# A change to a kernel

A Trainium2 kernel in raw Bass. Each change is traced through the code before it is run; then its result is given, and at the end why.

## The inputs

From the reference program:

~~~python
kernel_name = 'mk_xattn_ffn_d2_seqx_r4_5add20'
~~~

The reference program's inputs, by name, type and shape:

~~~text
x: float32 [4, 512, 256]
ctx_1024: float32 [4, 512, 256]
L0_xattn_W_diff: float32 [256, 256]
L0_xattn_b_diff: float32 [256]
L0_xattn_ln_g: float32 [256]
L0_xattn_ln_b: float32 [256]
L0_xattn_W1: float32 [1024, 256]
L0_xattn_b1: float32 [1024]
L0_xattn_W2: float32 [256, 1024]
L0_xattn_b2: float32 [256]
L0_ffn_W_in: float32 [256, 256]
L0_ffn_b_in: float32 [256]
L0_ffn_W_gate: float32 [256, 8]
L0_ffn_b_gate: float32 [8]
L0_ffn_W1: float32 [8, 256, 1024]
L0_ffn_b1: float32 [8, 1024]
L0_ffn_W2: float32 [8, 1024, 256]
L0_ffn_b2: float32 [8, 256]
L0_ffn_W_out: float32 [256, 256]
L0_ffn_b_out: float32 [256]
L1_xattn_Wq: float32 [256, 256]
L1_xattn_bq: float32 [256]
L1_xattn_Wk: float32 [256, 256]
L1_xattn_bk: float32 [256]
L1_xattn_Wv: float32 [256, 256]
L1_xattn_bv: float32 [256]
L1_xattn_Wo: float32 [256, 256]
L1_xattn_bo: float32 [256]
L1_ffn_w_red: float32 [256, 16]
L1_ffn_wg: float32 [8, 16]
L1_ffn_W1: float32 [8, 256, 512]
L1_ffn_b1: float32 [8, 512]
L1_ffn_W2: float32 [8, 512, 256]
L1_ffn_b2: float32 [8, 256]
~~~

## The kernel

This version passes the check below. Parts that the changes do not touch are left out, as marked.

~~~python
import numpy as np
import concourse.bass as bass
from concourse import mybir
from contextlib import ExitStack
from itertools import islice
F32 = mybir.dt.float32
F32R = mybir.dt.float32r
F16 = mybir.dt.float16
I32 = mybir.dt.int32
U32 = mybir.dt.uint32
ALU = mybir.AluOpType
ACT = mybir.ActivationFunctionType
AX = mybir.AxisListType
NB, TB, P, D = 4, 4, 128, 256
NT = NB * TB
S = 512
E = 8
TOK = 256
SUB = TOK // P
N0 = (2 * NT * P + E * (TOK - 1)) // TOK
N1 = (NT * P + E * (TOK - 1)) // TOK
H0, H1 = 1024, 512
NH, HD = 16, 16
WS = 64.0
VS = 64.0
LNES = float(np.log(1024.0))
class Queue:
    def __init__(self, sem):
        self.sem, self.n, self.items = sem, 0, []
    def __call__(self, fn, *waits, inc=True):
        self.items.append((fn, flat(waits), inc))
        if inc:
            self.n += 1
            return (self.sem, self.n)
        return None
    def last(self):
        return (self.sem, self.n)
    def play(self, eng):
        seen = {}
        for fn, waits, inc in self.items:
            for sem, value in waits:
                if value > seen.get(sem.name, 0):
                    eng.wait_ge(sem, value)
                    seen[sem.name] = value
            made = fn(eng)
            if inc:
                made.then_inc(self.sem, 1)
def flat(waits):
    out = []
    for w in waits:
        if w is None:
            continue
        if isinstance(w, list):
            out += flat(w)
        else:
            out.append(w)
    return out
class Buf:
    def __init__(self, ap, rel=None):
        self.ap, self.rel = ap[(slice(None),) * len(ap.shape)], rel or []
class Ring:
    def __init__(self, aps):
        self.bufs, self.at = [Buf(a) for a in aps], 0
    def take(self):
        b = self.bufs[self.at % len(self.bufs)]
        self.at += 1
        return b
def build(nc, a, out, stop=4):
    ctx = ExitStack()
    with ctx:
        base = [nc.sbuf_base + (-nc.sbuf_base) % 64]
        names = [0]
        def at(off, shape, dt=F32):
            names[0] += 1
            return nc.alloc_sbuf_tensor_at(f"t{names[0]}", shape, dt, offset=off)
        def size(shape, dt):
            n = 2 if dt == F16 else 4
            for s in shape[1:]:
                n *= s
            return n + (-n) % 32
        class Zone:
            def __init__(self, start, length):
                self.start, self.end, self.at = start, start + length, start
            def __call__(self, *shape, dt=F32):
                t = at(self.at, list(shape), dt)
                self.at += size(shape, dt)
                assert self.at <= self.end, (shape, self.at - self.end)
                return t
            def reset(self):
                self.at = self.start
        class Zones:
            def __init__(self, *zones):
                self.zones = zones
            def __call__(self, *shape, dt=F32):
                n = size(shape, dt)
                for z in self.zones:
                    if z.at + n <= z.end:
                        return z(*shape, dt=dt)
                raise AssertionError(("no room", shape, [z.end - z.at for z in self.zones]))
        def sem(name):
            return ctx.enter_context(nc.semaphore(name))
        K = 1024
        b0 = base[0]
        PZ = Zone(b0, 40 * K)
        WA = Zone(PZ.end, 20 * K)
        SZ = Zone(WA.end, 19 * K)
        MZ = Zone(SZ.end, 128 * K)
        assert MZ.end <= nc.sbuf_usable_end, (MZ.end, nc.sbuf_usable_end)
        T = Queue(sem("s_pe"))
        V = Queue(sem("s_dve"))
        A = Queue(sem("s_act"))
        G = Queue(sem("s_pool"))
        Y = Queue(None)
        chans = {}
        def dma(q, name, o, i, *waits):
            if name not in chans:
                chans[name] = [sem("d_" + name), 0]
            c = chans[name]
            c[1] += 16
            s, v = c[0], c[1]
            q(lambda e: e.dma_start(o, i).then_inc(s, 16), *waits, inc=False)
            return (s, v)
        def everyone():
            return [T.last(), V.last(), A.last(), G.last()] + [(c[0], c[1]) for c in chans.values()]
        PB = [ctx.enter_context(nc.psum_tensor(f"pb{i}", [128, 1024], F32)) for i in range(4)]
        def banks(ids):
            return Ring([PB[i // 2][:, i % 2 * 512:i % 2 * 512 + 512] for i in ids])
        def pairs(ids):
            return Ring([PB[i][:, :] for i in ids])
        def held(rings, toks):
            for r in rings:
                for b in r.bufs:
                    b.rel = toks
        X = PZ(128, NT, D)
        ident = PZ(128, 128)
        identh = PZ(128, 128, dt=F16)
        bc_off = PZ.at
        bc = PZ(128, 7, D)
        bgate = PZ(128, E)
        Win_off = PZ.at
        Win = PZ(128, 2, D)
        bin_off = PZ.at
        bin_ = PZ(128, D)
        Wg = PZ(128, 2, E)
        Wout_off = PZ.at
        Wout = PZ(128, 2, D)
        Wqkv = PZ(128, 4, 2, D)
        wred = PZ(128, 2, 16)
        wg8 = PZ(8, 16)
        pp = PZ(128, 16)
        b1m = PZ(128, 64)
        U = PZ(128, 128)
        ones = PZ(128, 128)
        io8 = PZ(128, E)
        ioj = PZ(128, 32)
        W1T = WA(128, 2, H0)
        W2T = WA(128, 8, D)
        WdT = WA(128, 2, D)
        lng, lnb, bdiff, b2a, bout, bo, bv = (bc[:, i, :] for i in range(7))
        ld = {}
        ld["ident"] = dma(Y, "ident", ident[:, :], a["ident"])
        xv = a["x"].rearrange("b (t p) d -> b p t d", p=128)
        cv = a["ctx_1024"].rearrange("b (t p) d -> b p t d", p=128)
        tx = {}
        def load_x(b):
            tx[b] = dma(Y, f"x{b}", X[:, 4 * b:4 * b + 4, :], xv[b])
        def bcast(n):
            return a[n].partition_broadcast(128)
        def loads_p():
            dma(Y, "wp", pp[:, :], a["pp"])
            for i, n in enumerate(["L0_xattn_ln_g", "L0_xattn_ln_b", "L0_xattn_b_diff", "L0_xattn_b2", "L0_ffn_b_out",
                                   "L1_xattn_bo", "L1_xattn_bv"]):
                t = dma(Y, "wp", bc[:, i, :], bcast(n))
            return t
        def loads_a():
            dma(Y, "wa", WdT[:, :, :], a["WdT"])
            dma(Y, "wa", W1T[:, :, :], a["W1T"])
            return dma(Y, "wa", W2T[:, :, :], a["W2T"])
        def loads_b():
            dma(Y, "wb", Win[:, :, :], a["Win"])
            dma(Y, "wb", bin_[:, :], bcast("L0_ffn_b_in"))
            dma(Y, "wb", Wg[:, :, :], a["Wg"])
            dma(Y, "wb", bgate[:, :], bcast("L0_ffn_b_gate"))
            dma(Y, "wb", U[:, :], a["U"])
            dma(Y, "wb", io8[:, :], a["io8"])
            dma(Y, "wb", ioj[:, :], a["ioj"])
            dma(Y, "wb", Wout[:, :, :], a["Wout"])
            return dma(Y, "wb", b1m[:, :], a["b1m0"])
        t_oneset = V(lambda e: e.memset(ones[:, :], 1.0))
        t_idh = V(lambda e: e.tensor_copy(identh[:, :], ident[:, :]), ld["ident"])
        def vts(o, i, s1, s2, o0, o1, *w):
            return V(lambda e: e.tensor_scalar(o, i, s1, s2, o0, o1), *w)
        def vtt(o, x, y, op, *w, q=None):
            return (q or V)(lambda e: e.tensor_tensor(o, x, y, op), *w)
        def vstt(o, x, s, y, o0, o1, *w):
            return V(lambda e: e.scalar_tensor_tensor(out=o, in0=x, scalar=s, in1=y, op0=o0, op1=o1), *w)
        def vcopy(o, i, *w):
            return V(lambda e: e.tensor_copy(o, i), *w)
        def act(o, i, f, *w, bias=0.0, scale=1.0, accum=None):
            if accum is None:
                return A(lambda e: e.activation(o, i, f, bias=bias, scale=scale), *w)
            return A(lambda e: e.activation(o, i, f, bias=bias, scale=scale, accum_out=accum), *w)
        def acopy(o, i, *w):
            return act(o, i, ACT.Copy, *w)
        def mm(o, l, r, st, sp, *w, inc=False, skip=False):
            return T(lambda e: e.matmul(o, l, r, start=st, stop=sp, skip_group_check=skip), *w, inc=inc)
        def tr(o, i, idn, *w, inc=False):
            return T(lambda e: e.transpose(o, i, idn), *w, inc=inc)
        smalls = []
        def rsqrt(v, n, tmp, *w, parts=128):
            y, i1, t1, hv = (tmp[0:parts, k * n:(k + 1) * n] for k in range(4))
            c = V(lambda e: e.tensor_single_scalar(i1.bitcast(I32), v.bitcast(I32), 1, ALU.logical_shift_right), *w)
            vts(hv, v, -0.5, None, ALU.mult, ALU.bypass)
            c = V(lambda e: e.tensor_scalar(y.bitcast(I32), i1.bitcast(I32), -1.0, float(0x5f3759df), ALU.mult, ALU.add), c)
            for _ in range(3):
                c = vtt(t1, y, hv, ALU.mult, c)
                c = vtt(t1, t1, y, ALU.mult, c)
                c = vstt(y, t1, 1.5, y, ALU.add, ALU.mult, c)
            return y, c
        def ln_stats(tiles, zone, *w):
            n = len(tiles)
            st, mv, ve, tmp = zone(128, n, 6), zone(128, n, 2), zone(128, n), zone(128, 4 * n)
            for i, t in enumerate(tiles):
                wi = w[0][i] if isinstance(w[0], list) and len(w[0]) == n and len(w) == 1 else list(w)
                s = V(lambda e, i=i, t=t: e.bn_stats(st[:, i, :], t), wi)
            for i in range(n):
                g = V(lambda e, i=i: e.bn_aggr(mv[:, i, :], st[:, i, :]), s)
            c = vts(ve[:, :], mv[:, :, 1], 1e-5, None, ALU.add, ALU.bypass, g)
            y, c = rsqrt(ve[:, :], n, tmp[:, :], c)
            return [(mv[:, i, 0:1], y[:, i:i + 1]) for i in range(n)], c
        def weave(*gens):
            gens = [g for g in gens if g is not None]
            while gens:
                for g in list(gens):
                    if next(g, gens) is gens:
                        gens.remove(g)
        def beside(main, *sides, drain=True):
            due = [0.0] * len(sides)
            for _ in main:
                for i, (side, rate) in enumerate(sides):
                    due[i] += rate
                    while due[i] >= 1:
                        due[i] -= 1
                        next(side, None)
            for side, _ in sides:
                weave(side if drain else None)
        def pause(n):
            for _ in range(n):
                yield
        def chain(*gens):
            for g in gens:
                yield from g
        def keep(g, box):
            box += (yield from g)
        load_x(0)
        t_wc = dma(Y, "wc", Wqkv[:, 1:3, :, :], a["Wqkv"][:, 1:3])
        PS = Zone(PZ.at, PZ.end - PZ.at)
        ww, d01, pi_keep = PS(128, 3, NT), PS(128, NT), PS(128, 2, NT)
        tei_keep = [PS(1, N0) for _ in range(3)]
        LNZ = Zones(Zone(SZ.start + 16 * K, 3 * K), PS)
        CT = [Buf(MZ(128, 4, D + 1)) for _ in range(2)]
        TQ, TC, LQ, LC = (Buf(MZ(128, 4, D)) for _ in range(4))
        DT = [Buf(MZ(128, 2, S)) for _ in range(2)]
        LT = [Buf(MZ(128, 2, S)) for _ in range(2)]
        ET = [Buf(MZ(128, 4, S)) for _ in range(2)]
        UB = Ring([MZ(128, D)[:, :] for _ in range(2)])
        UT = Ring([MZ(128, 2, 128)[:, :, :] for _ in range(2)])
        XB = [Buf(MZ(128, 4, D))]
        stage = [MZ.at, MZ.at + 8 * K, MZ.at + 12 * K, MZ.at + 16 * K]
        UZ = [Buf(MZ(128, 4, D)) for _ in range(1)] * 2
        Q = [Buf(MZ(128, 4, D)) for _ in range(3)]
        HT = [Buf(MZ(128, 2, S)) for _ in range(2)]
        gt_at = MZ.at
        GT = Ring([MZ(128, S)[:, :] for _ in range(10)])
        FZ = Zone(MZ.at, MZ.end - MZ.at)
        bT, bS, bY = banks([0, 1]), banks([2, 3, 4]), banks([5, 6, 7])
        t_neg = [V(lambda e, c=c: e.memset(c.ap[:, :, D:D + 1], -1.0)) for c in CT]
        st = {}
        def transpose4(ring, tiles, evac, *w):
            k = ring.take()
            for i, t in enumerate(tiles):
                tok = tr(k.ap[:, i * 128:(i + 1) * 128], t, ident[:, :], k.rel, ld["ident"], *w, inc=i == len(tiles) - 1)
            tok = evac(k.ap, tok)
            k.rel = [tok]
            return tok
        def pre(b):
            ct, q = CT[b % 2], Q[b % 3]
            tc = dma(Y, f"c{b % 2}", ct.ap[:, :, 0:D], cv[b], ct.rel)
            sc, tk = ln_stats([X[:, 4 * b + t, :] for t in range(4)], LNZ, tx[b])
            for t in range(4):
                tq = vts(q.ap[:, t, :], X[:, 4 * b + t, :], *sc[t], ALU.subtract, ALU.mult, tk, q.rel)
            yield from pause(2)
            sums, r = LNZ(128, 8), LNZ(128, 24)
            for t in range(4):
                th = act(TC.ap[:, t, :], ct.ap[:, t, 0:D], ACT.Tanh, tc, TC.rel, accum=sums[:, 4 + t:5 + t])
            for t in range(4):
                th = act(TQ.ap[:, t, :], q.ap[:, t, :], ACT.Tanh, tq, TQ.rel, accum=sums[:, t:t + 1])
            yield from pause(3)
            c = vts(r[:, 0:8], sums[:, :], 0.499, 128.0 + 1e-8, ALU.mult, ALU.add, th)
            c = V(lambda e: e.reciprocal(r[:, 0:8], r[:, 0:8]), c)
            vts(r[:, 8:16], r[:, 0:8], 0.499, None, ALU.mult, ALU.bypass, c)
            c = vts(r[:, 16:24], r[:, 0:8], 0.5, None, ALU.mult, ALU.bypass, c)
            yield
            for src, dst, o in ((TQ, LQ, 0), (TC, LC, 4)):
                for t in range(4):
                    tl = act(dst.ap[:, t, :], src.ap[:, t, :], ACT.Ln, c, dst.rel,
                             scale=r[:, 8 + o + t:9 + o + t], bias=r[:, 16 + o + t:17 + o + t])
            yield from pause(3)
            for src, o in ((TQ, 0), (TC, 4)):
                for t in range(4):
                    tp = vts(src.ap[:, t, :], src.ap[:, t, :], r[:, 8 + o + t:9 + o + t], r[:, 16 + o + t:17 + o + t],
                             ALU.mult, ALU.add, tl)
            tr_ = vtt(LQ.ap[:, :, :], LQ.ap[:, :, :], LC.ap[:, :, :], ALU.subtract, tl, q=G)
            td = vtt(TQ.ap[:, :, :], TQ.ap[:, :, :], TC.ap[:, :, :], ALU.subtract, tp)
            TC.rel, LC.rel = [td], [tr_]
            yield from pause(3)
            for c in range(2):
                e1 = transpose4(bT, [TQ.ap[:, t, c * 128:(c + 1) * 128] for t in range(4)],
                                lambda k, tok, c=c: acopy(DT[b % 2].ap[:, c, :], k, tok, DT[b % 2].rel), td)
                yield
            TQ.rel = [T.last()]
            tqb = vtt(q.ap[:, :, :], q.ap[:, :, :], bdiff.unsqueeze(1).to_broadcast([128, 4, D]), ALU.add, t_wp, th, tq, q=G)
            txb = vtt(X[:, 4 * b:4 * b + 4, :], X[:, 4 * b:4 * b + 4, :], lnb.unsqueeze(1).to_broadcast([128, 4, D]),
                      ALU.add, t_wp, tq, q=G)
            for c in range(2):
                e2 = transpose4(bT, [LQ.ap[:, t, c * 128:(c + 1) * 128] for t in range(4)],
                                lambda k, tok, c=c: acopy(LT[b % 2].ap[:, c, :], k, tok, LT[b % 2].rel), tr_)
                yield
            LQ.rel = [T.last()]
            st[b] = dict(tc=tc, e=[e1, e2], tqb=tqb, txb=txb)
        def s_exp(b):
            s = st[b]
            for mc in range(4):
                k = bS.take()
                for c in range(2):
                    tok = mm(k.ap, LT[b % 2].ap[:, c, mc * 128:(mc + 1) * 128], DT[b % 2].ap[:, c, :], c == 0, c == 1,
                             s["e"], k.rel, inc=c == 1)
                te = act(ET[b % 2].ap[:, mc, :], k.ap, ACT.Exp, tok, ET[b % 2].rel, scale=-1.0 / 16)
                k.rel = [te]
                yield
            DT[b % 2].rel = LT[b % 2].rel = [tok]
            s["te"] = te
        def rest(b):
            s, ct, q = st[b], CT[b % 2], Q[b % 3]
            rinv = LNZ(128, 4)
            tf, us = [], []
            for t in range(4):
                k = bY.take()
                for mc in range(4):
                    tok = mm(k.ap[:, 0:D + 1], ET[b % 2].ap[:, mc, t * 128:(t + 1) * 128], ct.ap[:, mc, :], mc == 0, mc == 3,
                             s["te"], s["tc"], t_neg, k.rel, inc=mc == 3)
                u = UB.take()
                c = V(lambda e, k=k, t=t: e.reciprocal(rinv[:, t:t + 1], k.ap[:, D:D + 1]), tok)
                c = vstt(u.ap, k.ap[:, 0:D], rinv[:, t:t + 1], ct.ap[:, t, 0:D], ALU.mult, ALU.add, c, u.rel)
                k.rel = [c]
                us.append((u, c))
                if t % 2 == 1:
                    yield
                    for tt in (t - 1, t):
                        u, c = us[tt]
                        kt = bT.take()
                        for cc in range(2):
                            tok = tr(kt.ap[:, cc * 128:(cc + 1) * 128], u.ap[:, cc * 128:(cc + 1) * 128], ident[:, :], c,
                                     kt.rel, inc=cc == 1)
                        u.rel = [tok]
                        ut = UT.take()
                        ev = acopy(ut.ap, kt.ap[:, 0:256].rearrange("p (c n) -> p c n", c=2), tok, ut.rel)
                        kt.rel = [ev]
                        ky = bY.take()
                        for cc in range(2):
                            tok = mm(ky.ap[:, 0:D], ut.ap[:, cc, :], WdT[:, cc, :], cc == 0, cc == 1, ev, t_wa, ky.rel,
                                     inc=cc == 1)
                        ut.rel = [tok]
                        f = vtt(q.ap[:, tt, :], ky.ap[:, 0:D], q.ap[:, tt, :], ALU.add, tok, s["tqb"])
                        ky.rel = [f]
                        tf.append(f)
                        yield
            ET[b % 2].rel = [tok]
            ct.rel = [T.last(), V.last()]
            sc, tk = ln_stats([q.ap[:, t, :] for t in range(4)], LNZ, tf)
            z = UZ[b % 2]
            for t in range(4):
                tz = vts(z.ap[:, t, :], q.ap[:, t, :], *sc[t], ALU.subtract, ALU.mult, tk, z.rel)
            tfb = vtt(q.ap[:, :, :], q.ap[:, :, :], b2a.unsqueeze(1).to_broadcast([128, 4, D]), ALU.add, tz, q=G)
            yield
            for c in range(2):
                eh = transpose4(bT, [z.ap[:, t, c * 128:(c + 1) * 128] for t in range(4)],
                                lambda k, tok, c=c: vts(HT[b % 2].ap[:, c, :], k, pp[:, c:c + 1], pp[:, 2 + c:3 + c],
                                                        ALU.mult, ALU.add, tok, HT[b % 2].rel), tz)
            z.rel = [T.last()]
            s["eh"], s["tfb"] = eh, tfb
            yield
        def mlp(b):
            s, q = st[b], Q[b % 3]
            gts = []
            for hc in range(8):
                k, g = bS.take(), GT.take()
                for c in range(2):
                    tok = mm(k.ap, W1T[:, c, hc * 128:(hc + 1) * 128], HT[b % 2].ap[:, c, :], c == 0, c == 1, s["eh"],
                             k.rel, inc=c == 1)
                tg = act(g.ap, k.ap, ACT.Gelu, tok, g.rel, bias=pp[:, 4 + hc:5 + hc])
                k.rel = [tg]
                gts.append((g, tg))
                yield
            HT[b % 2].rel = [tok]
            to = []
            for t in range(4):
                k = bY.take()
                for hc in range(8):
                    g, tg = gts[hc]
                    tok = mm(k.ap[:, 0:D], g.ap[:, t * 128:(t + 1) * 128], W2T[:, hc, :], hc == 0, hc == 7, tg, k.rel,
                             inc=hc == 7)
                    if t == 3:
                        g.rel = [(T.sem, T.n + (hc < 7))]
                o = vtt(q.ap[:, t, :], k.ap[:, 0:D], q.ap[:, t, :], ALU.add, tok, s["tfb"])
                k.rel = [o]
                to.append(o)
                yield
            sc, tk = ln_stats([q.ap[:, t, :] for t in range(4)], LNZ, to)
            z = XB[0]
            for t in range(4):
                tz = vstt(z.ap[:, t, :], q.ap[:, t, :], sc[t][0], lng, ALU.subtract, ALU.mult, tk, z.rel)
            q.rel = [tz]
            s["x1"] = []
            for t in range(4):
                tx1 = vstt(X[:, 4 * b + t, :], z.ap[:, t, :], sc[t][1], X[:, 4 * b + t, :], ALU.mult, ALU.add, tz, s["txb"])
                s["x1"].append(tx1)
            z.rel = [tx1]
            yield
        kd = nc.dram_tensor("kd", (NB, 2, 128, 2, S), F32, kind="Internal").ap()
        qd = nc.dram_tensor("qd", (NB, 2, 128, 2, S), F32, kind="Internal").ap()
        md = nc.dram_tensor("md", (NB, NH, S), F32, kind="Internal").ap()
        vd = nc.dram_tensor("vd", (NB, 128, 4, NH, 64), F16, kind="Internal").ap()
        tkd, tvd = {}, {}
        def project(ring, hl, src, wi, bi, c, *w):
            k = ring.take()
            for kk in range(2):
                tok = mm(k.ap, Wqkv[:, wi, kk, c * 128:(c + 1) * 128], src[:, kk, :], kk == 0, kk == 1, *w, k.rel, t_wc if wi == 1 else t_wd,
                         inc=kk == 1)
            hi = hl.ap[:, 0, :]
            th = act(hi, k.ap, ACT.Identity, tok, hl.rel, t_wp, bias=pp[:, bi + c:bi + c + 1])
            tl = vstt(hl.ap[:, 1, :], k.ap, pp[:, bi + c:bi + c + 1], hi.bitcast(F32), ALU.add, ALU.subtract, th, hl.rel)
            k.rel = [tl]
            return th, tl
        ctts = {}
        def kv_load(b):
            ct = KVC.take()
            ctts[b] = ct, dma(Y, f"ctt{b % 2}", ct.ap, a["ctxT"][b], ct.rel)
        def kv(b):
            ct, tct = ctts[b]
            for c in range(2):
                hl = KHL.take()
                th, tl = project(bS, hl, ct.ap, 1, 14, c, tct)
                tw = dma(G, f"kw{c}", kd[b].rearrange("q p c n -> p q c n")[:, :, c, :], hl.ap.bitcast(F32), th, tl)
                tkd[b] = tkd.get(b, []) + [tw]
                hl.rel = [tw]
                yield
            for t in range(4):
                k, f = bY.take(), VF.take()
                for kk in range(2):
                    tok = mm(k.ap[:, 0:D], ct.ap[:, kk, t * 128:(t + 1) * 128], Wqkv[:, 2, kk, :], kk == 0, kk == 1,
                             tct, k.rel, t_wc, inc=kk == 1)
                c = vstt(f.ap, k.ap[:, 0:D], VS, bv64[:, :], ALU.mult, ALU.add, tok, t_bv, f.rel)
                k.rel = [c]
                fv = f.ap.rearrange("p (h d) -> p h d", d=16)
                th = acopy(VAB.ap[:, t, :, 0:16], fv, c, VAB.rel, t_va)
                tl = vtt(VAB.ap[:, t, :, 32:48], fv, VAB.ap[:, t, :, 0:16], ALU.subtract, th)
                f.rel = [tl]
                yield
            ct.rel = [tok]
            if b + 2 < NB:
                kv_load(b + 2)
            tvd[b] = dma(G, f"vw{b}", vd[b], VAB.ap, tl)
            VAB.rel = [tvd[b]]
        gz = Zone(gt_at, 28 * K)
        KVC = Ring([gz(128, 2, S) for _ in range(2)])
        KHL = Ring([gz(128, 2, S, dt=F32R) for _ in range(2)])
        VAB = Buf(gz(128, 4, NH, 64, dt=F16))
        VF = Ring([gz(128, D) for _ in range(2)])
        bv64 = gz(128, D)
        t_wp = loads_p()
        t_bv = vts(bv64[:, :], bv, VS, None, ALU.mult, ALU.bypass, t_wp)
        t0 = V(lambda e: e.memset(VAB.ap[:, :, :, 16:64], 0.0))
        t_va = V(lambda e: e.memset(VAB.ap[:, :, :, 16:17], VS), t0)
        def finish():
            ov = out.rearrange("b (t p) d -> p (b t) d", p=128)
            t = dma(Y, "out", ov, X[:, :, :], everyone())
            Y(lambda e: e.wait_ge(*t), inc=False)
        def emit():
            block = ctx.enter_context(nc.Block())
            @block.sync
            def _(eng):
                Y.play(eng)
            @block.gpsimd
            def _(eng):
                G.play(eng)
            @block.scalar
            def _(eng):
                A.play(eng)
            @block.vector
            def _(eng):
                V.play(eng)
            @block.tensor
            def _(eng):
                T.play(eng)
        buf0 = nc.dram_tensor("buf0", (N0 * TOK, 2 * D), F16, kind="Internal").ap()
        obuf0 = nc.dram_tensor("obuf0", (N0 * TOK, D), F32, kind="Internal").ap()
        buf1 = nc.dram_tensor("buf1", (N1 * TOK, 2 * D), F16, kind="Internal").ap()
        obuf1 = nc.dram_tensor("obuf1", (N1 * TOK, D), F32, kind="Internal").ap()
        def zero_rows(buf, n):
            return dma(Y, buf.tensor.name, buf.rearrange("(j p) d -> p j d", p=128),
                       zt[:, :].unsqueeze(1).to_broadcast([128, n * SUB, 2 * D]), t_zt, T.last())
        class Weights:
            def __init__(self, zone, e1, e2):
                self.w1h, self.w1l = zone(128, e1, dt=F16), zone(128, e1, dt=F16)
                self.w2h, self.w2l = zone(128, e2, dt=F16), zone(128, e2, dt=F16)
                self.t1, self.t2 = [], []
        CH = 1024
        QR, R0, RATE0 = 2, 1.2, 1.55
        SP, MP = (1.4, 1.4), 5
        def split_weights(src, hi, lo, n, ring, tag, *w, late=()):
            toks, ahead, r = [], [], [slice(i * CH, (i + 1) * CH) for i in range(n // CH)]
            def fetch(i):
                s = ring.take()
                ahead.append((s, dma(Y, f"{tag}{ring.at % len(ring.bufs)}", s.ap, src[:, r[i]], s.rel, *w)))
            for i in range(len(ring.bufs)):
                fetch(i)
            yield
            for i in range(len(r)):
                s, td = ahead.pop(0)
                th = act(hi[:, r[i]], s.ap, ACT.Copy, td, *w, *late, scale=WS)
                yield
                tl = vstt(lo[:, r[i]], s.ap, WS, hi[:, r[i]], ALU.mult, ALU.subtract, th, td, *w, *late)
                s.rel = [tl]
                toks = [tl]
                if i + len(ring.bufs) < len(r):
                    fetch(i + len(ring.bufs))
                yield
            return toks
        def routing(ns, idx, nt_max, zone, *w):
            O = [zone(128, NT, E) for _ in range(ns)]
            M = O[0] if ns == 1 else zone(128, NT, E)
            C = [zone(128, NT, E) for _ in range(2)]
            tot, tmp = zone(128, NT, E), zone(128, NT, E)
            sm, smi, cmp, tef = zone(128, 6, E), zone(128, E), zone(1, nt_max, E), zone(1, nt_max)
            tei = [zone(1, nt_max) for _ in range(3)]
            pf, pi = zone(128, ns, NT), zone(128, ns, NT)
            io = io8[:, :].unsqueeze(1).to_broadcast([128, NT, E])
            for s in range(ns):
                c = vtt(O[s][:, :, :], io, idx[:, s, :].unsqueeze(2).to_broadcast([128, NT, E]), ALU.is_equal, *w)
            if ns == 2:
                c = vtt(M[:, :, :], O[0][:, :, :], O[1][:, :, :], ALU.add, c)
            m2 = M[:, :, :].rearrange("p t e -> p (t e)")
            k1, k2 = bY.take(), bY.take()
            mm(k1.ap[:, 0:128], U[:, :], m2, True, True, c, k1.rel, *w)
            tp = mm(k2.ap[:, 0:128], ones[:, :], m2, True, True, k2.rel, t_oneset, inc=True)
            c = vcopy(tot[:, :, :], k2.ap[:, 0:128].rearrange("p (t e) -> p t e", e=E), tp)
            k2.rel = [c]
            cur = tot
            for i, sh in enumerate((1, 2, 4, 8)):
                nx = C[i % 2]
                vcopy(nx[:, 0:sh, :], cur[:, 0:sh, :], c)
                c = vtt(nx[:, sh:, :], cur[:, sh:, :], cur[:, 0:NT - sh, :], ALU.add, c)
                cur = nx
            V(lambda e: e.tensor_scalar(smi[:, :].bitcast(I32), cur[:, NT - 1, :], float(TOK - 1), None, ALU.add, ALU.bypass), c)
            c = V.last()
            c = V(lambda e: e.tensor_single_scalar(smi[:, :].bitcast(I32), smi[:, :].bitcast(I32), 8, ALU.logical_shift_right), c)
            c = vcopy(sm[:, 0, :], smi[:, :].bitcast(I32), c)
            p = 0
            for i, sh in enumerate((1, 2, 4)):
                vcopy(sm[:, i + 1, 0:sh], sm[:, p, 0:sh], c)
                c = vtt(sm[:, i + 1, sh:], sm[:, p, sh:], sm[:, p, 0:E - sh], ALU.add, c)
                p = i + 1
            vtt(sm[:, 4, :], sm[:, 3, :], sm[:, 0, :], ALU.subtract, c)
            ce = vtt(cmp[:, :, :], sm[0:1, 3, :].unsqueeze(1).to_broadcast([1, nt_max, E]),
                     ioj[0:1, 0:nt_max].unsqueeze(2).to_broadcast([1, nt_max, E]), ALU.is_le, c)
            ce = V(lambda e: e.tensor_reduce(tef[:, :], cmp[:, :, :], AX.X, ALU.add), ce)
            return O, M, C, cur, tot, tmp, sm, k1, ce, tef, tei, pf, pi, c
        def positions(ns, r, hc):
            O, M, C, cur, tot, tmp, sm, k1, ce, tef, tei, pf, pi, c = r
            n2 = 2 * hc * 128
# ... lines 582 to 595 left out
        def scatter(buf, rows, pi, ns, tag, *w):
            for t in range(NT):
                for s in range(ns):
                    name = tag
                    chans.setdefault(name, [sem("d_" + name) if name not in chans else chans[name][0], 0])
                    ch = chans[name]
                    ch[1] += 16
                    G(lambda e, t=t, s=s, ch=ch: e.indirect_dma_start(
                        out=buf, out_offset=bass.IndirectOffsetOnAxis(ap=pi[:, s, t:t + 1].bitcast(U32), axis=0),
                        in_=rows[:, t, :], in_offset=None).then_inc(ch[0], 16), *w, inc=False)
            return (ch[0], ch[1])
        def experts(zone, buf, obuf, n, HC, W, func, b1m, b2m, tei, tag, *w, deep=False):
# ... lines 608 to 619 left out
            regs = {}
            def reg(q, key, src, top):
                def go(e):
                    regs[key] = e.value_load(src, min_val=0, max_val=top)
                q(go, *w, inc=False)
            fetched = []
            def fetch(j):
                if j < n:
                    x = xr.take()
                    fetched.append((x, dma(Y, f"{tag}x{xr.at % 2}", x.ap, bv_[j], x.rel, *w)))
# ... lines 630 to 694 left out
            tout, mids = [], None
            fetch(0)
            fetch(1)
            nxt = load(0)
            for j in range(n):
                fetch(j + 2)
                cur = up(j, *nxt)
                if j + 1 < n:
                    nxt = load(j + 1)
                if deep and mids is not None:
                    tout = tout[-1:] + down(j - 1, mids)
                mids = cur
# ... lines 707 to 711 left out
        def gather(obuf, pi, s, t, dst, name, *w):
            chans.setdefault(name, [sem("d_" + name) if name not in chans else chans[name][0], 0])
            ch = chans[name]
            ch[1] += 16
            G(lambda e: e.indirect_dma_start(
                out=dst, out_offset=None, in_=obuf,
                in_offset=bass.IndirectOffsetOnAxis(ap=pi[:, s, t:t + 1].bitcast(U32), axis=0)).then_inc(ch[0], 16),
                *w, inc=False)
            return (ch[0], ch[1])
        W0 = Weights(Zone(MZ.start, 128 * K), E * 2 * H0, E * 2 * H0)
        HL = at(SZ.start, [128, NT, 2 * D], F16)
        rz = Zone(FZ.at, 8 * K)
        XN = HF = Buf(FZ(128, 4, D))
        XT_ = HT_ = Buf(FZ(128, 4, D))
        SR = Ring([FZ(128, CH) for _ in range(2)] + [at(o, [128, CH]) for o in stage])
        zt = FZ(128, 2 * D, dt=F16)
        t_zt = V(lambda e: e.memset(zt[:, :], 0.0))
        lgz, top, idxu = FZ(128, NT, E), FZ(128, NT, 8), FZ(128, NT, 8)
        b2m0 = at(WA.start, [128, E * D])
        SRW = Ring([at(WA.start + 8 * K + 4 * K * i, [128, CH]) for i in range(3)])
        def moe_pre(b):
            sc, tk = ln_stats([X[:, 4 * b + t, :] for t in range(4)], FZ, st[b]["x1"])
            for t in range(4):
                c = vts(XN.ap[:, t, :], X[:, 4 * b + t, :], *sc[t], ALU.subtract, ALU.mult, tk, XN.rel)
            yield from pause(MP)
            xt4 = XT_.ap[:, :, :].rearrange("p a n -> p (a n)").rearrange("p (c n) -> p c n", c=2)
            for c2 in range(2):
                ev = transpose4(bT, [XN.ap[:, t, c2 * 128:(c2 + 1) * 128] for t in range(4)],
                                lambda k, tok: acopy(xt4[:, c2, :], k, tok, XT_.rel), c)
            XN.rel = [T.last()]
            yield from pause(2)
            for t in range(4):
                k = bY.take()
                for c2 in range(2):
                    tok = mm(k.ap[:, 0:D], xt4[:, c2, t * 128:(t + 1) * 128], Win[:, c2, :], c2 == 0, c2 == 1, ev, t_wb,
                             k.rel, inc=c2 == 1)
                th = vtt(HF.ap[:, t, :], k.ap[:, 0:D], bin_[:, :], ALU.add, tok, HF.rel, t_wb)
                k.rel = [th]
                if t % 2:
                    yield
            XT_.rel = [tok]
            hs = HL[:, 4 * b:4 * b + 4, :]
            tc_ = acopy(hs[:, :, 0:D], HF.ap[:, :, :], th)
            ht4 = HT_.ap[:, :, :].rearrange("p a n -> p (a n)").rearrange("p (c n) -> p c n", c=2)
            for c2 in range(2):
                ev = transpose4(bT, [HF.ap[:, t, c2 * 128:(c2 + 1) * 128] for t in range(4)],
                                lambda k, tok: acopy(ht4[:, c2, :], k, tok, HT_.rel), th)
            tl = vtt(hs[:, :, D:2 * D], HF.ap[:, :, :], hs[:, :, 0:D], ALU.subtract, tc_, q=G)
            HF.rel = [T.last(), tl]
            yield from pause(2)
            k = bY.take()
            for t in range(4):
                for c2 in range(2):
                    tok = mm(k.ap[:, t * E:(t + 1) * E], ht4[:, c2, t * 128:(t + 1) * 128], Wg[:, c2, :], c2 == 0, c2 == 1,
                             ev, t_wb, k.rel, inc=c2 == 1)
            HT_.rel = [tok]
            lg = lgz[:, 4 * b:4 * b + 4, :]
            c = vtt(lg, k.ap[:, 0:4 * E].rearrange("p (t e) -> p t e", e=E), bgate[:, :].unsqueeze(1).to_broadcast([128, 4, E]),
                    ALU.add, tok)
            k.rel = [c]
            for t in range(4):
                tt = 4 * b + t
                cm = V(lambda e, tt=tt: e.max(top[:, tt, :], lgz[:, tt, :]), c)
            for t in range(4):
                tt = 4 * b + t
                ci = V(lambda e, tt=tt: e.max_index(idxu[:, tt, :].bitcast(U32), top[:, tt, :], lgz[:, tt, :]), cm)
            st[b]["i"], st[b]["hl"] = ci, tl
            yield
        kvs = chain(*[kv(b) for b in range(NB)])
        def head(b):
            yield from pre(b)
            yield from s_exp(b)
        h0 = head(0)
        kv_load(0)
        next(h0)
        kv_load(1)
        load_x(1)
        t_wa = loads_a()
        load_x(2)
        load_x(3)
        t_wd = dma(Y, "wd", Wqkv[:, ::3, :, :], a["Wqkv"][:, ::3])
        t_wb = loads_b()
        beside(h0, (kvs, 1.0), drain=False)
        for b in range(NB):
            weave(head(b + 1) if b + 1 < NB else None, rest(b), mlp(b - 1) if b else kvs, moe_pre(b - 2) if b >= 2 else None)
            if b == 0:
                done = [*tkd[NB - 1], tvd[NB - 1], T.last(), V.last(), A.last()]
                held((GT,), done)
                XN.rel = XT_.rel = done
            if b == 2:
                tzero0 = zero_rows(buf0, N0)
                tzero1 = zero_rows(buf1, N1)
        free = [T.last(), V.last(), A.last(), G.last()]
        held((SR,), free)
        sp1 = keep(split_weights(a["w1m0"], W0.w1h, W0.w1l, E * 2 * H0, SR, "wm", free), W0.t1)
        beside(mlp(NB - 1), (moe_pre(NB - 2), 1.0), (sp1, SP[0]), drain=False)
        if stop == 1:
            finish()
            emit()
            return
        free = [T.last(), V.last(), A.last(), G.last()]
        tb2 = dma(Y, "b2m0", b2m0[:, :], a["L0_ffn_b2"].rearrange("e d -> (e d)").partition_broadcast(128), free)
        sp2w = list(free)
        sp2 = keep(split_weights(a["w2m0"], W0.w2h, W0.w2l, E * 2 * H0, SRW, "wp", free, late=sp2w), W0.t2)
        beside(moe_pre(NB - 1), (sp1, SP[1]), drain=False)
        cis, hls = [st[b]["i"] for b in range(NB)], [st[b]["hl"] for b in range(NB)]
        idxf = rz(128, 2, NT)
        c = vcopy(idxf[:, :, :], idxu[:, :, 0:2].bitcast(U32).rearrange("p t s -> p s t"), cis, hls)
        c1 = vtt(d01[:, :], top[:, :, 1], top[:, :, 0], ALU.subtract, cis)
        c1 = act(d01[:, :], d01[:, :], ACT.Exp, c1)
        c1 = vts(ww[:, 2, :], d01[:, :], 1.0, None, ALU.add, ALU.bypass, c1)
        c1 = V(lambda e: e.reciprocal(ww[:, 0, :], ww[:, 2, :]), c1)
        tw = vtt(ww[:, 1, :], d01[:, :], ww[:, 0, :], ALU.mult, c1)
# ... lines 825 to 829 left out
        txo = [vtt(X[:, 4 * b:4 * b + 4, :], X[:, 4 * b:4 * b + 4, :], bout.unsqueeze(1).to_broadcast([128, 4, D]),
                   ALU.add, cis, q=G) for b in range(NB)]
        weave(sp1)
        sp2w += [*W0.t1, tpos, te0, tw, tzero0, tzero1]
        weave(sp2)
        ez = Zones(Zone(SZ.start, 16 * K), Zone(WA.start + 8 * K, 12 * K), Zone(SZ.start + 16 * K, 3 * K))
        te0 = experts(ez, buf0, obuf0, N0, 8, W0, ACT.Relu, b1m, b2m0, tei0, "e0", tsc, te0, tb2, t_wb, W0.t2)
        bar = everyone()
        cz = Zones(Zone(WA.start, 18 * K), Zone(SZ.start, 16 * K))
        GB = Ring([at(MZ.start + 64 * K + 2 * K * i, [128, 2, D]) for i in range(NT)])
        MO = Ring([cz(128, 4, D) for _ in range(2)])
        MT = Ring([cz(128, 2, S) for _ in range(2)])
# ... lines 842 to 882 left out
        def norms(bs):
            sc, tk = ln_stats([X[:, 4 * b + t, :] for b in bs for t in range(4)], LZ, [t for b in bs for t in st[b]["x2"]])
            shift = LZ(128, len(sc))
            for i, (m, r) in enumerate(sc):
                ts = vstt(shift[:, i:i + 1], m, -1.0, r, ALU.mult, ALU.mult, tk)
            for i, b in enumerate(bs):
                st3[b]["ln"] = sc[4 * i:4 * i + 4], shift[:, 4 * i:4 * i + 4], ts
# ... lines 890 to 938 left out
        def load_v(b):
            st3[b]["v"] = dma(Y, f"va{b % 2}", VA[b % 2].ap, vd[b], tvd[b], VA[b % 2].rel)
            yield
        def maxima(b, ahead=None):
            s, mx = st3[b], MXB[b % 2]
            for half in range(2):
# ... lines 945 to 967 left out
        LAG, RATE, GAP = 4, 1.1, 3
        def attend(b, share):
            s, va = st3[b], VA[b % 2]
            cxv = CX.ap.rearrange("p a n -> p (a n)").rearrange("p (t h d) -> p t h d", t=4, h=NH)
            pend, late, box = [], [], {"n": 0}
            def av(j, h, kp, eh, el, th, tl):
                if kp == 0:
                    box["ko", j] = bO[j].take()
# ... lines 976 to 991 left out
            def norm(at, g, o, ev):
# ... lines 993 to 1003 left out
                return vtt(dst, dst, tm.ap, ALU.add, c1, c2)
            def split(n, e32, eh, el, t32, th, h, kp):
                if th is None:
                    th = vcopy(eh.ap, e32.ap, t32, eh.rel)
                tl = vtt(el.ap, e32.ap, eh.ap, ALU.subtract, th, t32, el.rel, q=V if n % 8 in share[1] else G)
                e32.rel = [tl]
                pend.append((h % 2, h, kp, eh, el, th, tl))
# ... lines 1011 to 1047 left out
            s["tail"] = tail(b, pend, late, av, norm, ring)
        def tail(b, pend, late, av, norm, ring):
            s = st3[b]
            while pend:
# ... lines 1052 to 1077 left out
        QS = [MZ(128, 8, S, dt=F32R) for _ in range(2)]
        KS = [MZ(128, NH, S, dt=F32R) for _ in range(2)]
        VA = [Buf(MZ(128, 4, NH, 64, dt=F16), bar) for _ in range(2)]
        EZ = Zones(Zone(WA.start, 18 * K), Zone(SZ.start, 16 * K))
        E32 = Ring([EZ(128, 2, S) for _ in range(3)])
        EH = Ring([EZ(128, 2, S, dt=F16) for _ in range(LAG + 2)])
        EL = Ring([EZ(128, 2, S, dt=F16) for _ in range(LAG + 1)])
        LZ = Zone(bin_off, K)
        MT_off, QHL_off, CX_off = WA.start + 18 * K, MZ.at, MZ.at + 4 * K
        QHL = [Buf(MZ(128, 2, S, dt=F32R), bar)]
        CX = Buf(MZ(128, 4, D), bar)
        QHL.append(Buf(at(MZ.at, [128, 2, S], F32R), bar))
        XN_ = Buf(MZ(128, 4, D), bar)
        XTR = Ring([MZ(128, 2, S) for _ in range(1)])
        MT_ = Buf(at(MT_off, [128, S], F32R), bar)
        AZ = Zone(SZ.start + 16 * K, 3 * K)
        MXB = [AZ(128, 4, NH) for _ in range(2)]
        RC, RD = Ring([AZ(128, 4, 2, 1) for _ in range(2)]), Ring([AZ(128, 4, 2, 16) for _ in range(2)])
        ebias, zero = AZ(128, 1), AZ(128, 32)
        OS = Ring([at(Win_off, [128, S]), at(Wout_off, [128, S])])
# ... lines 1098 to 1100 left out
        tz = V(lambda e: e.memset(MT_.ap[32:33, :].bitcast(F32), 0.0), bar)
        t1row = V(lambda e: e.memset(MT_.ap[64:65, :].bitcast(F32), 1.0), bar)
        t_ln = V(lambda e: e.memset(ebias[:, :], LNES), bar)
        def clear(i, q, *w):
            qrel[i, 0] = qrel[i, 1] = [q(lambda e: e.memset(QS[i][:, :, :].bitcast(F32), 0.0), *w)]
            t0 = acopy(KS[i][:, :, :].rearrange("p h (a n) -> p (h a) n", n=32), zero[:, :].unsqueeze(1).to_broadcast([128, NH * 16, 32]), tz0, *w)
            for j in range(2):
                t0_ = dma(Y, f"one{i}", KS[i][64 * j + 48:64 * j + 49, :, :].bitcast(F32).rearrange(
                    "o (p j) n -> o p j n", j=2)[:, :, j, :],
                    MT_.ap[64:65, :].bitcast(F32).unsqueeze(1).to_broadcast([1, 8, S]), t0, t1row)
            krel[i, 0] = krel[i, 1] = [t0_]
            load_qk(i, "k")
            weave(load_v(i))
# ... lines 1114 to 1117 left out
        def load_half(b, half):
            load_qk(b, "q", half)
            load_qk(b, "k", half)
# ... lines 1121 to 1129 left out
        clear(1, G, [b.rel for b in GB.bufs])
        m0 = maxima(0)
        weave(islice(m0, 33))
        def second_q():
            yield from qprep(1)
            load_qk(1, "q")
        EZ1 = Zones(Zone(WA.start, 18 * K), Zone(SZ.start, 16 * K))
        KS_off, VA_off = MZ.start + 32 * K, MZ.start + 96 * K
        BZ = Zone(bc_off, 5 * K)
# ... lines 1139 to 1144 left out
        WZ = Zone(KS_off, 64 * K)
# ... lines 1146 to 1201 left out
        def gates(bs):
            for b in bs:
                yield from gate(b)
        def up_weights():
            SR1.bufs[0].rel = SR1.bufs[1].rel = VA[0].rel
            yield from keep(split_weights(a["w1m1"], W1.w1h, W1.w1l, E * 2 * H1, SR1, "wn", bar3), W1.t1)
        bO = [Ring([PB[0][64 * j:64 * j + 64, 512:1024]]) for j in range(2)]
        bM, bS = banks([2, 3]), pairs([2, 3])
# ... lines 1210 to 1237 left out
        for _ in range(LAG):
# ... lines 1239 to 1256 left out
        GB = Ring([at(MZ.start + 16 * K + K * i, [128, D]) for i in range(NT)])
# ... lines 1258 to 1270 left out
    def kmaj(w, k):
        return c(w.reshape(k, 128, w.shape[-1]).transpose(1, 0, 2))
    def heads(w):
        return w.reshape(-1, 4, 2, 2, 16).transpose(0, 2, 3, 4, 1).reshape(w.shape)
# ... lines 1275 to 1285 left out
    pp = np.zeros((128, 16), f)
# ... lines 1287 to 1308 left out
def kernel(**inputs):
    import concourse.bacc as bacc
    from concourse.bass_utils import run_bass_kernel_spmd
    arrays = layouts({n: np.asarray(x) for n, x in inputs.items()})
    nc = bacc.Bacc("TRN2", target_bir_lowering=False, num_devices=1)
    aps = {n: nc.dram_tensor("in_" + n, x.shape, mybir.dt.from_np(x.dtype), kind="ExternalInput").ap()
           for n, x in arrays.items()}
    out = nc.dram_tensor("out_0", (NB, S, D), F32, kind="ExternalOutput").ap()
    build(nc, aps, out)
    r = run_bass_kernel_spmd(nc, [{"in_" + n: x for n, x in arrays.items()}], core_ids=[0])
    return r.results[0]["out_0"]
~~~

## The check

Each version is built for the chip and then run in the instruction-level simulator with its race detector on. The run must end, and the outputs must be finite and agree with the reference within bounds. A version can fail by a data race, a semaphore race, a deadlock, NaN or inf, wrong values, a read of memory that it has not written, or a refusal by the build. The simulator fills memory that was never written with NaN and refuses most reads of bytes that still belong to an earlier tile.

## Change 1, to the kernel above

~~~diff
--- before.py
+++ after.py
@@ -153,8 +153,8 @@
         ones = PZ(128, 128)
         io8 = PZ(128, E)
         ioj = PZ(128, 32)
-        W1T = WA(128, 2, H0)
-        W2T = WA(128, 8, D)
+        W1x = [WA(128, 2 * H0, dt=F16) for _ in range(2)]
+        W2x = [WA(128, 8 * D, dt=F16) for _ in range(2)]
         WdT = WA(128, 2, D)
         lng, lnb, bdiff, b2a, bout, bo, bv = (bc[:, i, :] for i in range(7))
         ld = {}
@@ -173,9 +173,7 @@
                 t = dma(Y, "wp", bc[:, i, :], bcast(n))
             return t
         def loads_a():
-            dma(Y, "wa", WdT[:, :, :], a["WdT"])
-            dma(Y, "wa", W1T[:, :, :], a["W1T"])
-            return dma(Y, "wa", W2T[:, :, :], a["W2T"])
+            return dma(Y, "wa", WdT[:, :, :], a["WdT"])
         def loads_b():
             dma(Y, "wb", Win[:, :, :], a["Win"])
             dma(Y, "wb", bin_[:, :], bcast("L0_ffn_b_in"))
@@ -269,9 +267,10 @@
         stage = [MZ.at, MZ.at + 8 * K, MZ.at + 12 * K, MZ.at + 16 * K]
         UZ = [Buf(MZ(128, 4, D)) for _ in range(1)] * 2
         Q = [Buf(MZ(128, 4, D)) for _ in range(3)]
-        HT = [Buf(MZ(128, 2, S)) for _ in range(2)]
+        HT = [Buf(MZ(128, 2, 2, S, dt=F16)) for _ in range(2)]
         gt_at = MZ.at
-        GT = Ring([MZ(128, S)[:, :] for _ in range(10)])
+        G32 = Ring([MZ(128, S)[:, :] for _ in range(2)])
+        GT = Ring([MZ(128, 2, S, dt=F16) for _ in range(8)])
         FZ = Zone(MZ.at, MZ.end - MZ.at)
         bT, bS, bY = banks([0, 1]), banks([2, 3, 4]), banks([5, 6, 7])
         t_neg = [V(lambda e, c=c: e.memset(c.ap[:, :, D:D + 1], -1.0)) for c in CT]
@@ -385,22 +384,34 @@
             yield
             for c in range(2):
                 eh = transpose4(bT, [z.ap[:, t, c * 128:(c + 1) * 128] for t in range(4)],
-                                lambda k, tok, c=c: vts(HT[b % 2].ap[:, c, :], k, pp[:, c:c + 1], pp[:, 2 + c:3 + c],
-                                                        ALU.mult, ALU.add, tok, HT[b % 2].rel), tz)
-            z.rel = [T.last()]
-            s["eh"], s["tfb"] = eh, tfb
+                                lambda k, tok, c=c: vts(z.ap[:, :, c * 128:(c + 1) * 128], k.rearrange("p (t n) -> p t n", t=4),
+                                                        pp[:, c:c + 1], pp[:, 2 + c:3 + c], ALU.mult, ALU.add, tok), tz)
+            ht = HT[b % 2]
+            zc = z.ap.rearrange("p t (c n) -> p c t n", c=2)
+            hi, lo = (ht.ap[:, i, :, :].rearrange("p c (t n) -> p c t n", t=4) for i in range(2))
+            for c in range(2):
+                th = acopy(hi[:, c], zc[:, c], eh, ht.rel)
+            for c in range(2):
+                tl = vtt(lo[:, c], zc[:, c], hi[:, c], ALU.subtract, th, eh, ht.rel, q=G)
+            z.rel = [tl]
+            s["eh"], s["tfb"] = [th, tl], tfb
             yield
         def mlp(b):
             s, q = st[b], Q[b % 3]
             gts = []
             for hc in range(8):
-                k, g = bS.take(), GT.take()
-                for c in range(2):
-                    tok = mm(k.ap, W1T[:, c, hc * 128:(hc + 1) * 128], HT[b % 2].ap[:, c, :], c == 0, c == 1, s["eh"],
-                             k.rel, inc=c == 1)
-                tg = act(g.ap, k.ap, ACT.Gelu, tok, g.rel, bias=pp[:, 4 + hc:5 + hc])
+                k, g32, g = bS.take(), G32.take(), GT.take()
+                seq = [(W1x[w], i, c) for w, i in ((0, 0), (1, 0), (0, 1)) for c in range(2)]
+                for n, (w, i, c) in enumerate(seq):
+                    off = c * H0 + hc * 128
+                    tok = mm(k.ap, w[:, off:off + 128], HT[b % 2].ap[:, i, c, :], n == 0, n == 5, s["eh"], t_w1,
+                             k.rel, inc=n == 5)
+                tg = act(g32.ap, k.ap, ACT.Gelu, tok, g32.rel, bias=pp[:, 4 + hc:5 + hc], scale=1.0 / WS)
                 k.rel = [tg]
-                gts.append((g, tg))
+                th = vcopy(g.ap[:, 0, :], g32.ap, tg, g.rel)
+                tl = vtt(g.ap[:, 1, :], g32.ap, g.ap[:, 0, :], ALU.subtract, th, tg, g.rel, q=G)
+                g32.rel = [tl]
+                gts.append((g, [th, tl]))
                 yield
             HT[b % 2].rel = [tok]
             to = []
@@ -408,11 +419,12 @@
                 k = bY.take()
                 for hc in range(8):
                     g, tg = gts[hc]
-                    tok = mm(k.ap[:, 0:D], g.ap[:, t * 128:(t + 1) * 128], W2T[:, hc, :], hc == 0, hc == 7, tg, k.rel,
-                             inc=hc == 7)
+                    for n, (i, w) in enumerate(((0, 0), (0, 1), (1, 0))):
+                        tok = mm(k.ap[:, 0:D], g.ap[:, i, t * 128:(t + 1) * 128], W2x[w][:, hc * D:(hc + 1) * D],
+                                 hc == 0 and n == 0, hc == 7 and n == 2, tg, t_w2, k.rel, inc=hc == 7 and n == 2)
                     if t == 3:
                         g.rel = [(T.sem, T.n + (hc < 7))]
-                o = vtt(q.ap[:, t, :], k.ap[:, 0:D], q.ap[:, t, :], ALU.add, tok, s["tfb"])
+                o = vstt(q.ap[:, t, :], k.ap[:, 0:D], 1.0 / WS, q.ap[:, t, :], ALU.mult, ALU.add, tok, s["tfb"])
                 k.rel = [o]
                 to.append(o)
                 yield
@@ -472,6 +484,26 @@
                 kv_load(b + 2)
             tvd[b] = dma(G, f"vw{b}", vd[b], VAB.ap, tl)
             VAB.rel = [tvd[b]]
+        CH = 1024
+        def split_weights(src, hi, lo, n, ring, tag, *w, late=()):
+            toks, ahead, r = [], [], [slice(i * CH, (i + 1) * CH) for i in range(n // CH)]
+            def fetch(i):
+                s = ring.take()
+                ahead.append((s, dma(Y, f"{tag}{ring.at % len(ring.bufs)}", s.ap, src[:, r[i]], s.rel, *w)))
+            for i in range(min(len(ring.bufs), len(r))):
+                fetch(i)
+            yield
+            for i in range(len(r)):
+                s, td = ahead.pop(0)
+                th = act(hi[:, r[i]], s.ap, ACT.Copy, td, *w, *late, scale=WS)
+                yield
+                tl = vstt(lo[:, r[i]], s.ap, WS, hi[:, r[i]], ALU.mult, ALU.subtract, th, td, *w, *late)
+                s.rel = [tl]
+                toks = [tl]
+                if i + len(ring.bufs) < len(r):
+                    fetch(i + len(ring.bufs))
+                yield
+            return toks
         gz = Zone(gt_at, 28 * K)
         KVC = Ring([gz(128, 2, S) for _ in range(2)])
         KHL = Ring([gz(128, 2, S, dt=F32R) for _ in range(2)])
@@ -515,28 +547,8 @@
                 self.w1h, self.w1l = zone(128, e1, dt=F16), zone(128, e1, dt=F16)
                 self.w2h, self.w2l = zone(128, e2, dt=F16), zone(128, e2, dt=F16)
                 self.t1, self.t2 = [], []
-        CH = 1024
-        QR, R0, RATE0 = 2, 1.2, 1.55
+        QR, R0, RATE0 = 3, 1.3, 1.6
         SP, MP = (1.4, 1.4), 5
-        def split_weights(src, hi, lo, n, ring, tag, *w, late=()):
-            toks, ahead, r = [], [], [slice(i * CH, (i + 1) * CH) for i in range(n // CH)]
-            def fetch(i):
-                s = ring.take()
-                ahead.append((s, dma(Y, f"{tag}{ring.at % len(ring.bufs)}", s.ap, src[:, r[i]], s.rel, *w)))
-            for i in range(len(ring.bufs)):
-                fetch(i)
-            yield
-            for i in range(len(r)):
-                s, td = ahead.pop(0)
-                th = act(hi[:, r[i]], s.ap, ACT.Copy, td, *w, *late, scale=WS)
-                yield
-                tl = vstt(lo[:, r[i]], s.ap, WS, hi[:, r[i]], ALU.mult, ALU.subtract, th, td, *w, *late)
-                s.rel = [tl]
-                toks = [tl]
-                if i + len(ring.bufs) < len(r):
-                    fetch(i + len(ring.bufs))
-                yield
-            return toks
         def routing(ns, idx, nt_max, zone, *w):
             O = [zone(128, NT, E) for _ in range(ns)]
             M = O[0] if ns == 1 else zone(128, NT, E)
@@ -781,6 +793,11 @@
         def head(b):
             yield from pre(b)
             yield from s_exp(b)
+        t_w1, t_w2 = [], []
+        SR0 = Ring([at(gz.at + 4 * K * i, [128, CH]) for i in range(3)])
+        assert gz.at + 12 * K <= MZ.end
+        sp0 = chain(keep(split_weights(a["W1T"].rearrange("p c n -> p (c n)"), *W1x, 2 * H0, SR0, "wa1"), t_w1),
+                    keep(split_weights(a["W2T"].rearrange("p c n -> p (c n)"), *W2x, 8 * D, SR0, "wa2"), t_w2))
         h0 = head(0)
         kv_load(0)
         next(h0)
@@ -790,13 +807,14 @@
         load_x(2)
         load_x(3)
         t_wd = dma(Y, "wd", Wqkv[:, ::3, :, :], a["Wqkv"][:, ::3])
+        next(sp0)
         t_wb = loads_b()
         beside(h0, (kvs, 1.0), drain=False)
         for b in range(NB):
-            weave(head(b + 1) if b + 1 < NB else None, rest(b), mlp(b - 1) if b else kvs, moe_pre(b - 2) if b >= 2 else None)
+            weave(head(b + 1) if b + 1 < NB else None, rest(b), mlp(b - 1) if b else kvs, None if b else sp0, moe_pre(b - 2) if b >= 2 else None)
             if b == 0:
                 done = [*tkd[NB - 1], tvd[NB - 1], T.last(), V.last(), A.last()]
-                held((GT,), done)
+                held((GT, G32), done)
                 XN.rel = XT_.rel = done
             if b == 2:
                 tzero0 = zero_rows(buf0, N0)
~~~

### Trace

1. The hunks in order.
   - W1T and W2T (8 KiB each) become `W1x` and `W2x`, two fp16 tiles of 4 KiB each. WA still holds 18 of 20 KiB.
   - `loads_a` keeps only WdT.
   - HT becomes (2,2,S) fp16. The 10 GT buffers become 2 in G32 and 8 fp16 pairs in GT.
   - `rest` writes the affine result into z, then splits it into HT.
   - `mlp` uses three fp16 products per contraction piece, with WS scaling undone.
   - `split_weights` and `CH` move up, and the prefetch becomes `min(len(ring.bufs), len(r))`.
   - QR, R0 and RATE0 change.
   - New names are t_w1, t_w2, SR0 (three 4 KiB buffers at `gz.at`) and sp0. `next(sp0)` is added, sp0 joins the weave at b=0, and `held` covers G32.

2. Sizes. HT is 2·2·512·2 = 4096 B, as before. G32 2·2048 plus GT 8·2048 is 20480 B, equal to the former 10·2048. So FZ still starts at gt_at+20480.
   MZ before gt_at in bytes: CT 8256, TQ/TC/LQ/LC 16384, DT 8192, LT 8192, ET 16384, UB 2048, UT 2048, XB 4096, UZ 4096, Q 12288, HT 8192. The sum is 90176, which leaves 40896 of 131072.
   gz takes KVC 8192, KHL 8192, VAB 8192, VF 2048, bv64 1024 = 27648. SR0 ends at 27648+12288 = 39936, so the assert holds.

3. `rest`: is z overwritten while still being read? The affine for c writes columns c·128.. of z after `tok` of the transposes that read those columns. The c=1 transposes read the other half. acopy waits `eh`, the last Vector instruction, and the Pool subtraction waits `th` and `eh`. `z.rel = [tl]` follows both readers, since tl waits th. Pool touches only SBUF here. Closed.

4. `mlp` arithmetic. `W1x` holds 64·W1 as hi and lo. The sequence is hi·hi, lo·hi, hi·lo over two c, with start at n=0 and stop at n=5. Gelu takes `scale=1.0 / WS`. In the second product start is hc=0,n=0 and stop is hc=7,n=2, and the `vstt` multiplies by 1/64. Each matmul pairs fp16 with fp16. Values are sound.
   G32 reuse: `g32.rel = [tl]`, and tl waits th, so both readers are covered.

5. t_w1 and t_w2: are the lists filled when `mlp` reads them? `keep` fills them when sp0 ends, and the weave at b=0 drains sp0. mlp(0) is built at b=1. The last tl on Vector follows every earlier tl, and each tl waited for its own ScalarE copy. Closed.

6. SR0 trips. W1: n=2048, CH=1024, so two chunks, and `min(3, 2)` takes buffers 0 and 1. W2: two chunks, and the ring pointer is at 2, so the fetches use buffer 2 and then buffer 0. Buffer 0 waits its tl. DMA channels are wa11, wa12, wa20, wa21, one increment each.

7. What else owns the bytes gt_at+27648..39936? FZ gives XN at 20480, XT_ at 24576, SR's two buffers at 28672 and 32768, zt at 36864..37888, then lgz, top, idxu to 39424, then the statistics.
   - XT_ overlaps buffer 0, but `XN.rel = XT_.rel = done` holds V.last and A.last, taken after sp0.
   - SR waits `free`.
   - lgz, top, idxu and the statistics are written by Vector only from b=2. By then Vector has waited for later tokens of its own (`st[0]["x1"]`, at the start of `moe_pre(0)`), which cover its own reads of SR0, and each of those waited for the ScalarE copy.
   - zt remains: buffer 2 spans 35840..39936 and contains all of zt.

8. zt has one writer: `t_zt = V(lambda e: e.memset(zt[:, :], 0.0))`, queued before the main loop. Is its order against the DMA into buffer 2 missing? That buffer has empty `rel`, so the DMA names no wait. The sync queue carries earlier waits, however.
   h0 yields 16 times in `pre` and 4 in `s_exp`, and one is spent by `next(h0)`. So `beside` advances kvs 19 times, and kv(0), with six yields, reaches `kv_load(b + 2)` on the seventh. That DMA waits kv(0)'s last matmul, which reused bY's first bank and so waited a Vector token later than t_zt. The buffer-2 fetch is queued afterwards, in the weave. The memset is therefore ordered before the DMA, and this is no race.

9. The order makes the result definite: the zeros are overwritten with W2T, fp32 words 256..511 of chunk 0. No later line clears zt again. At b=2, `tzero0 = zero_rows(buf0, N0)` and `zero_rows(buf1, N1)` read zt, waiting `t_zt` and `T.last()`. mlp(0) waited t_w2, so this read is ordered after the W2 load too. buf0 and buf1 are then filled with halves of fp32 weights read as fp16.

10. What do those rows carry? buf0 has N0 = (4096+2040)//256 = 23 tiles, 5888 rows, while the scatter writes 2·2048 = 4096. So 1792 rows keep the fill. The low half of an fp32 weight is in effect random, and as fp16 its exponent is all ones about once in 32. Each filled row holds 256 such halves, about eight NaN or inf values.
    The lines of `experts` are left out, but `fetch` is printed and runs for j below n, whole tiles included, so the matmul path takes in these rows. Whether a real row is mixed with a padding row there is not printed.

11. Remaining places. b2m0 and SRW reuse WA after `free`, which follows the last mlp. `loads_a` still returns the WdT token for `t_wa`. All waits refer to tokens already created on in-order queues, so no cycle forms. The uses of QR, R0 and RATE0 are not printed.

12. Weighing. No race and no build refusal follows from the printed lines. The certain fault is the loss of zt's zeros to SR0's third buffer. Its first sign should be NaN or inf in the padding rows of the expert stage. Wrong finite values are less likely, and a pass would need those values to be tolerated on the way and kept out of the gathered rows. The forecast is NaN or inf.

Verdict before the run: it produces NaN or inf (chance of passing: 14 in 100).

### Result

The version read memory that it had not written, or went out of bounds.

~~~text
RuntimeError: Attempt to read data for sbuf tensor t84_132 (id: 89) accessed memory that's potentially conflicting with
  - t94_142 (line 75, 
~~~

## Trying a fix

Steps 7 to 9 found it. Counting `at` calls, t84 is `zt` and t94 is the third buffer of `SR0`; line 75, where the text is cut, belongs to t94. The new `SR0` sets it off. The repair must clear `zt` after that buffer's last reader, before `zero_rows`.

~~~diff
--- before.py
+++ after.py
@@ -738,5 +738,4 @@
         SR = Ring([FZ(128, CH) for _ in range(2)] + [at(o, [128, CH]) for o in stage])
         zt = FZ(128, 2 * D, dt=F16)
-        t_zt = V(lambda e: e.memset(zt[:, :], 0.0))
         lgz, top, idxu = FZ(128, NT, E), FZ(128, NT, 8), FZ(128, NT, 8)
         b2m0 = at(WA.start, [128, E * D])
@@ -816,4 +815,5 @@
                 done = [*tkd[NB - 1], tvd[NB - 1], T.last(), V.last(), A.last()]
                 held((GT, G32), done)
+                t_zt = V(lambda e: e.memset(zt[:, :], 0.0), done)
                 XN.rel = XT_.rel = done
             if b == 2:
~~~

The weave at b=0 drains sp0, so `done` covers every `SR0` reader, and the W2 load precedes its Vector reader. The moved memset then owns the bytes of `zt` until both `zero_rows` calls, which wait for it. No space is added, and the new wait names only earlier tokens, so no cycle forms. The left-out users of QR, R0 and RATE0 could still hide a second fault. A pass is likely. Chance of passing: 85 in 100.

The patched version passed the check.

The run confirms that clearing `zt` after the b=0 weave ends the refusal and that no second fault shows; the patched version was not run on a chip. The fault is cured, with more order than needed: `done` also makes Vector wait for TensorE, ScalarE and the `kd` and `vd` writes. "The repair must clear `zt`" is too strong: two buffers in `SR0` would end at 35840, below `zt`.

## Why change 1 failed

The rule is the check's own: most reads of bytes last written through another tile are refused, and the read of `zt` in `zero_rows` is one of them. It decides the case although every wait in `zero_rows` is met, because waits order the accesses and do not bring back the zeros. In the earlier passing kernel there was no `SR0`, and `gz` ended at 27648, below `zt`.

A chip would copy W2T bits into `buf0` and `buf1` in place of zeros, by the code's own order. Whether padding rows spoil an output depends on lines left out of `experts`; not run.

The trace in hindsight. The forecast missed the outcome but named the cause: the run stopped at a refused read, not at a bad value. Steps 7 to 9 decided it and hold; their byte ranges recount exactly, and the patched version passes with the memset moved after the load.

Step 12 is false: "Its first sign should be NaN or inf in the padding rows of the expert stage". The first sign is the read of `zt` in `zero_rows`, queued at b=2, before any expert runs. The stated check refuses most reads of another tile's data, and step 9 had already found such a read.

Step 10 rests on left-out lines of `experts`; its 23 tiles, 5888 and 1792 rows recount correctly, but its NaN estimate was never reached.

To carry over. When a change adds a staging buffer at a hand-computed offset, list every tile already placed on those bytes and check for one that is initialised early and read late; in this simulator most such reads are refused before their wrong values can spread.
